# A change to a kernel

A Trainium2 kernel in raw Bass. Each change is traced through the code before it is run; then its result is given, and at the end why.

## The inputs

From the reference program:

~~~python
kernel_name = 'mk_recurrent_d1_jaxref_r8_1110f9'
~~~

The reference program's inputs, by name, type and shape:

~~~text
L0_attn_hidden_states: float32 [4, 512, 256]
L0_attn_qkv_w: float32 [3072, 256]
L0_attn_g_w: float32 [2048, 256]
L0_attn_b_w: float32 [16, 256]
L0_attn_gk_w: float32 [16, 256]
L0_attn_conv_w: float32 [3072, 4]
L0_attn_out_norm_w: float32 [128]
L0_attn_o_w: float32 [256, 2048]
L0_ffn_w1: float32 [704, 256]
L0_ffn_w2: float32 [704, 256]
L0_ffn_w3: float32 [256, 704]
~~~

## The kernel

This version passes the check below. Parts that the changes do not touch are left out, as marked.

~~~python
from contextlib import ExitStack
import concourse.bass as bass
from concourse import mybir
F32 = mybir.dt.float32
BF16 = mybir.dt.bfloat16
I32 = mybir.dt.int32
ALU = mybir.AluOpType
ACT = mybir.ActivationFunctionType
AX = mybir.AxisListType
P = 128
NB = 4
HG = 4
NC = 4
SEQ = NC * P
NG = 4
NI = NB * NG
D = 256
KD = D // P
F = 704
FM = 6
FR = F - (FM - 1) * P
NT = 2 * HG + 2
# ... lines 23 to 25 left out
C_ID, C_STR, C_ONES, C_EYE, C_NEG, C_EVEN, C_ODD = 0, 128, 256, 384, 640, 704, 705
C_ALL = 706
C_CAU, C_IND, C_THREE, C_TRI = C_ALL, C_ALL + P, C_ALL + P + HG * P, C_ALL + (2 + HG) * P
C_END = C_TRI + P
class Count:
    def __init__(self, sem, per, step=1, start=0):
        self.sem, self.per, self.step, self.start = sem, per, step, start
    def after(self, n, k):
        return (n * self.per + k) * self.step + self.start
def wait(eng, count, n, k):
    v = count.after(n, k)
    if not isinstance(v, int) or v > count.start:
        eng.wait_ge(count.sem, v)
# ... lines 39 to 61 left out
def ring():
    uses = []
    for stage in ORDER["pe"]:
        name, j, shift = parts_of(stage)
        if name in FREED:
            uses.append((stage, FREED[name][0], j if name == "QR" else j + 1, shift < 0))
        elif f"{name}{j}" in FREED:
            uses.append((f"{name}{j}", FREED[f"{name}{j}"][0], 1, False))
    return uses + [None] * (-len(uses) % BANKS)
# ... lines 71 to 83 stand in the diff
        body(2 * i + 1, 1)
        body(2 * i + 2, 0)
    body(NI - 1, 1)
    body(NI, 0)
RSQRT_STEPS = 3 + 3 * NEWTON
def rsqrt_steps(dve, sem, done, x, h, y, t):
    dve.wait_ge(sem, done)
    dve.tensor_scalar(h, x, -0.5, None, ALU.mult).then_inc(sem, 1)
    dve.tensor_scalar(y.bitcast(I32), x.bitcast(I32), 1, None, ALU.arith_shift_right).then_inc(sem, 1)
    dve.wait_ge(sem, done + 2)
    dve.tensor_scalar(y.bitcast(I32), y.bitcast(I32), -1.0, RSQRT_SEED, ALU.mult, ALU.add).then_inc(sem, 1)
    for i in range(NEWTON):
        dve.wait_ge(sem, done + 3 + 3 * i)
        dve.tensor_tensor(t, y, y, ALU.mult).then_inc(sem, 1)
        dve.wait_ge(sem, done + 4 + 3 * i)
        dve.tensor_tensor(t, t, h, ALU.mult).then_inc(sem, 1)
        dve.wait_ge(sem, done + 5 + 3 * i)
        dve.scalar_tensor_tensor(y, t, 1.5, y, ALU.add, ALU.mult).then_inc(sem, 1)
def attention_kernel(nc, x, wa, cw, bgk, wo, onw, w1t, w2t, w3t, cst, rows, diag, tri_d, out):
    ctx = ExitStack()
    with ctx:
        def sb(name, shape, dt=F32):
            return ctx.enter_context(nc.sbuf_tensor(name, shape, dt))
        def two(name, cols, dt=F32):
            return [sb(f"{name}{j}", [P, cols], dt) for j in range(2)]
        xnT = sb("xnT", [P, KD, NB * SEQ])
        acc = sb("acc", [P, NB * NC * D])
        cs = sb("cs", [P, C_ALL])
# ... lines 112 to 117 left out
        wv = sb("wv", [P, 1])
        KT, Kn, Vn = two("KT", SEQ), two("Kn", SEQ), two("Vn", SEQ)
        QT, SG, BP, PT = two("QT", 4 * SEQ), two("SG", 4 * SEQ), two("BP", 4 * SEQ), two("PT", 4 * SEQ)
        rk, eq2, so = two("rk", NC), two("eq2", 16), two("so", 16)
        wk, sR, dec = two("wk", 16), two("sR", 16), two("dec", 16)
        T, U = sb("T", [P, 4 * SEQ]), two("U", 4 * SEQ)
        OB = sb("OB", [P, 4 * SEQ])
# ... lines 125 to 131 stand in the diff
        gsb = VT
        Xf, X32, X64 = sb("Xf", [P, SEQ]), sb("X32", [P, SEQ]), sb("X64", [P, HG * 64])
        RY = sb("RY", [P, SEQ])
        S, o2 = sb("S", [P, SEQ]), sb("o2", [P, SEQ])
        Kh, OT = two("Kh", SEQ), two("OT", SEQ)
        blkB, blkU, blkt = sb("blkB", [P, 16, 16]), sb("blkU", [P, 16, 16]), sb("blkt", [P, 64])
        blkO = sb("blkO", [P, 16, 32])
        newton = [sqr[0][:, 16 * j:16 * j + 16] for j in range(4)]
        kx, fx, fo = sb("kx", [P, NC]), sb("fx", [P, 16]), sb("fo", [P, 16])
        nhalf = sb("nhalf", [P, 16])
        banks = [ctx.enter_context(nc.psum_tensor(f"bank{j}", [P, 512], F32)) for j in range(8)]
        bX, bZ, bO, bY, bS = banks[3:8]
        def sem(name):
            return ctx.enter_context(nc.semaphore(name))
# ... lines 146 to 154 left out
        X = [QT[t // 8][:, (t % 8) * D:(t % 8 + 1) * D] for t in range(16)]
# ... lines 156 to 163 left out
        with nc.Block() as block:
# ... lines 165 to 170 left out
            def _(sp):
                xv = x.rearrange("(n t p) d -> n p t d", p=P, n=2)
                for j in range(2):
                    sp.dma_start(QT[j][:, :].rearrange("p (t d) -> p t d", d=D), xv[j]).then_inc(s_x, 16)
                sp.dma_start(cs[:, :], cst[:, 0:C_ALL]).then_inc(s_c, 16)
                sp.dma_start(c0, cst[:, C_ALL:C_END]).then_inc(s_c, 16)
                sp.dma_start(bgs, bgk).then_inc(s_bg, 16)
                sp.dma_start(wv[:, :], onw).then_inc(s_bg, 16)
                for q in range(4):
                    sp.wait_ge(s_split, 5)
                    sp.dma_start(rows[q * P:(q + 1) * P], rowp[:, q]).then_inc(s_rows, 16)
                sp.wait_ge(s_rows, 64)
            @block.gpsimd
            def _(pool):
                for t in (Xf, X32, X64, HX, GX):
                    pool.memset(t[:], 0.0).then_inc(s_init, 1)
                pool.memset(acc[:, :], 0.0).then_inc(s_init, 1)
                for t in U:
                    pool.memset(t[:, :], 0.0).then_inc(s_init, 1)
                pool.memset(nhalf[:, :], -0.5).then_inc(s_init, 1)
                pool.wait_ge(s_c, 32)
                pool.wait_ge(s_init, 9)
                for c in range(NC):
                    pool.tensor_copy(GX[:, c, :], c0[:, C_IND - C_ALL:C_IND - C_ALL + 512]).then_inc(s_init, 1)
                    pool.tensor_copy(HX[:, c, :], c0[:, C_THREE - C_ALL:C_THREE - C_ALL + P]).then_inc(s_init, 1)
                pool.tensor_copy(cau[:, :], c0[:, C_CAU - C_ALL:C_CAU - C_ALL + P]).then_inc(s_init, 1)
                pool.tensor_copy(one3[:, :], c0[:, C_THREE - C_ALL:C_THREE - C_ALL + P]).then_inc(s_init, 1)
                pool.tensor_copy(idb[:, :], ident).then_inc(s_init, 1)
            @block.vector
            def _(dve):
                dve.wait_ge(s_x, 32)
                for t in range(16):
                    dve.bn_stats(bst[:, 6 * t:6 * t + 6], X[t]).then_inc(s_ln, 1)
# ... lines 204 to 211 left out
                for t in range(16):
                    if t == 0:
                        dve.wait_ge(s_ln, 33 + RSQRT_STEPS)
                    dve.tensor_scalar(X[t], X[t], mv[:, 2 * t:2 * t + 1], ty[:, t:t + 1],
                                      ALU.subtract, ALU.mult).then_inc(s_ln, 1)
                for q in range(8):
                    if q % 2:
                        dve.wait_ge(s_xt, q + 1)
                        dve.tensor_copy(xnT[:, q // 4, (q % 4) * 512:(q % 4 + 1) * 512], banks[q][:, :]).then_inc(s_xte, 1)
                dve.wait_ge(s_z, 1)
                dve.tensor_copy(zs, banks[0][:, :]).then_inc(s_zc, 1)
                dve.wait_ge(s_zc, 1)
                dve.tensor_scalar(na, zs, -1.0, None, ALU.mult).then_inc(s_zc, 1)
# ... lines 225 to 227 left out
                dve.scalar_tensor_tensor(spl, zs, 0.0, ez, ALU.min, ALU.subtract).then_inc(s_zc, 1)
                dve.wait_ge(s_zc, 3)
                sv = spl.rearrange("p (b c o) -> p b c o", b=NB, c=NC)
                for b in range(NB):
                    for dst, o, f in ((gl, 0, 1.0 / 16.0), (lb, 16, 1.0)):
                        dve.tensor_scalar(dst[:, b * 64:(b + 1) * 64].rearrange("p (g c h) -> p g c h", g=NG, c=NC),
                                          sv[:, b, :, o:o + 16].rearrange("p c (g h) -> p g c h", g=NG),
                                          f, None, ALU.mult).then_inc(s_g, 1)
                dve.wait_ge(s_eg, 2)
                dve.wait_ge(s_g, 8)
                dve.tensor_copy(Gs, banks[1][:, 0:256]).then_inc(s_g, 1)
                dve.tensor_tensor(Hs, lb, banks[1][:, 0:256], ALU.subtract).then_inc(s_g, 1)
                dve.wait_ge(s_g, 10)
                dve.tensor_tensor(Ws, Hs, banks[1][:, 256:512], ALU.add).then_inc(s_w, 1)
                dve.wait_ge(s_bg, 32)
                dve.tensor_scalar(wv[:, :], wv[:, :], 0.5, None, ALU.mult).then_inc(s_w, 1)
# ... lines 244 to 247 left out
                dve.tensor_copy(rp[0], banks[2][:, :].rearrange("p (q t) -> p q t", q=4)).then_inc(s_split, 1)
                dve.wait_ge(s_split, 1)
                dve.tensor_tensor(rf, banks[2][:, :].rearrange("p (q t) -> p q t", q=4), rp[0], ALU.subtract).then_inc(s_split, 1)
# ... lines 251 to 253 left out
                dve.tensor_tensor(rr, rf, rp[1], ALU.subtract).then_inc(s_split, 1)
# ... lines 255 to 257 left out
            def _(act):
                for q in range(0, 8, 2):
                    act.wait_ge(s_xt, q + 1)
                    act.copy(xnT[:, q // 4, (q % 4) * 512:(q % 4 + 1) * 512], banks[q][:, :]).then_inc(s_xte, 1)
                act.wait_ge(s_abs, 1)
                act.activation(ez, na, ACT.Exp).then_inc(s_exp, 1)
                act.wait_ge(s_exp, 1)
                act.activation(ez, ez, ACT.Ln, bias=1.0).then_inc(s_log, 1)
                act.wait_ge(s_cum, 1)
                act.activation(eG[:, :], banks[1][:, 0:256], ACT.Exp).then_inc(s_eg, 1)
                act.activation(eGC[:, :], banks[1][:, 256:512], ACT.Exp).then_inc(s_eg, 1)
                act.wait_ge(s_w, 1)
                act.activation(wK[:, :], Ws, ACT.Exp).then_inc(s_eg, 1)
                act.wait_ge(s_eg, 1)
                act.mul(eG[:, :], eG[:, :], -1.0).then_inc(s_eg, 1)
            @block.tensor
            def _(pe):
                pe.wait_ge(s_c, 32)
                for q in range(8):
                    kk, tq = q // 4, q % 4
                    pe.wait_ge(s_ln, 33 + RSQRT_STEPS + 4 * tq + 4)
                    for j in range(4):
                        mm = pe.transpose(banks[q][:, j * P:(j + 1) * P], X[4 * tq + j][:, kk * P:(kk + 1) * P], ident)
                    mm.then_inc(s_xt, 1)
                pe.wait_ge(s_bg, 32)
                pe.wait_ge(s_xte, 8)
                for t in range(16):
                    for kk in range(KD):
                        mm = pe.matmul(banks[0][:, 32 * t:32 * t + 32], xnT[:, kk, t * P:(t + 1) * P], bgs[:, kk, :],
                                       start=(kk == 0), stop=(kk == KD - 1))
                mm.then_inc(s_z, 1)
                pe.wait_ge(s_g, 8)
                pe.matmul(banks[1][:, 0:256], c0[:, C_TRI - C_ALL:C_TRI - C_ALL + P], gl, start=True, stop=True)
                pe.matmul(banks[1][:, 256:512], cs[:, C_ONES:C_ONES + P], gl, start=True, stop=True).then_inc(s_cum, 1)
                pe.wait_ge(s_g, 10)
# ... lines 293 to 298 stand in the diff
            gate=4, sub=32, x16=4, xm=4, z16=4, t16=4, u32=4, t32=4, x32=4, xe32=4, z32=4, u64=4, x64=4, xe64=4, z64=4, uf=4,
            ks=3, rr=3, y=4, ye=4, o=4, oe=4, su=3, s=3, kh=3, o2=4, sr=4, fx=1, nf=1, clr=3, fs=4, otp=4, ot=4,
            outp=4, acc=4).items()}
        C["outp"].start = C["clr"].start = 1
        for name, per in dict(wkv=1, wq=1, wg=1, cl=1, wol=1, rowl=6, dgw=8, dgr=1, tuw=1, ur=8).items():
# ... lines 304 to 306 left out
        def wait_bank(pe, name, n):
            j, m = RING_AT[name] - BANKS, n
            while True:
                if j < 0:
                    j, m = j + len(RING), m - 1
                    if isinstance(m, int) and m < 0:
                        return
                use = RING[j]
                here = use is not None
                if here and isinstance(m, int):
                    here = 2 <= m < NI + 2 if use[3] else m < NI
                if here:
                    wait(pe, C[use[1]], m - 2 if use[3] else m, use[2])
                    return
                j -= BANKS
        with nc.Block() as block:
            @block.tensor
            def _(pe):
                def project(n, p, t):
                    name = f"P{t}" if t < 6 else f"G{t - 6}"
                    if t in (0, 2, 6):
                        wait(pe, C[{0: "wkv", 2: "wq", 6: "wg"}[t]], n, 1)
                    wait_bank(pe, name, n)
                    for kk in range(KD):
                        mm = pe.matmul(bank(name)[:, :], wt[:, t if t < 6 else t - 4, kk, :], xnT[:, kk, bass.ds((n // NG) * SEQ, SEQ)],
                                       start=(kk == 0), stop=(kk == KD - 1))
                    mm.then_inc(C["proj"].sem, 1)
# ... lines 334 to 346 left out
                def rows_of(src, ready, k, name, done):
                    def go(n, p, _):
                        wait(pe, C[ready], n, k)
                        wait_bank(pe, name, n)
                        t = src[p] if isinstance(src, list) else src
                        for c in range(NC):
                            mm = pe.transpose(bank(name)[:, c * P:(c + 1) * P], t[:, c * P:(c + 1) * P], ident)
                        mm.then_inc(C[done].sem, 1)
# ... lines 355 to 370 left out
                def exponent(n, p, c):
                    wait(pe, C["rowl"], n, 6)
                    wait_bank(pe, f"E{c}", n)
# ... lines 374 to 376 left out
                def row_g(n, p, c):
                    wait_bank(pe, f"QR{c}", n)
                    pe.matmul(bank(f"QR{c}")[:, :], one3[:, :], GX[:, c, :], start=True, stop=True).then_inc(C["qrp"].sem, 1)
# ... lines 380 to 384 left out
                def out_t(n, p, c):
                    wait(pe, C["fs"], n, c + 1)
                    wait_bank(pe, f"OT{c}", n + 2)
# ... lines 388 to 391 left out
                def out_proj(n, p, c):
                    wait(pe, C["ot"], n, c + 1)
                    wait(pe, C["wol"], n, 1)
                    wait_bank(pe, f"OUT{c}", n + 2)
# ... lines 396 to 405 left out
                def la(n, p, c):
                    wait(pe, C["t16"], n, c + 1)
                    wait(pe, C["xe64"], n, c)
                    for h in range(HG):
                        mm = pe.matmul(pair(bX, h, 0), heads(BP[p], c)[:, h, :], half(T, c, 0, 16)[h], start=True, stop=True)
                    mm.then_inc(C["x16"].sem, 1)
# ... lines 412 to 417 stand in the diff
                def lc(n, p, c):
                    wait(pe, C["t32"], n, c + 1)
                    for h in range(HG):
                        mm = pe.matmul(pair(bX, h, 0), heads(BP[p], c)[:, h, :], half(T, c, 0, 32)[h], start=True, stop=True)
                    mm.then_inc(C["x32"].sem, 1)
                def ld(n, p, c):
# ... lines 424 to 439 left out
                def ra(n, p, c):
                    wait(pe, C["s"], n, c)
                    wait(pe, C["oe"], n, c)
                    pe.matmul(bO[:, :], KT[p][:, c * P:(c + 1) * P], S[:, :], start=True, stop=True).then_inc(C["ks"].sem, 1)
# ... lines 444 to 468 left out
                def rd(n, p, c):
                    wait(pe, C["kh"], n, c + 1)
# ... lines 471 to 478 left out
                bodies(pe, "pe", dict(
                    P=project, G=lambda n, p, t: project(n, p, t + 6), GR=gram, GT=gram_t,
                    TK=rows_of(KT, "silu", 1, "TK0", "tkp"), TV=rows_of(VT, "silu", 2, "TV0", "tvp"),
                    SK=stats_k, SQ=stats_q, E=exponent, QR=row_g, QK=qk, OT=out_t, OUT=out_proj,
                    La=la, Lb=lb_, Lc=lc, Ld=ld, Le=le, Lf=lf, Ra=ra, Rb=rb, Rc=rc, Rd=rd))
            @block.scalar
            def _(act):
                def conv_start(n, p, t):
                    if t == 0:
                        wait(act, C["cl"], n, 1)
                    wait(act, C["proj"], n, t + 1)
                    wait(act, C["silu"], n, t - 1)
                    act.copy(xr[t % 2][:, :], bank(f"P{t}")[:, :])
                    act.activation(cacc[t % 2][:, :], bank(f"P{t}")[:, :], ACT.Identity,
                                   scale=cwt[:, t, 3:4]).then_inc(C["raw"].sem, 1)
# ... lines 494 to 498 left out
                    act.activation(th[t % 2][:, :], cacc[t % 2][:, :], ACT.Tanh, scale=0.5).then_inc(C["th"].sem, 1)
# ... lines 500 to 505 left out
                    act.activation(th[h % 2][:, :], bank(f"G{h}")[:, :], ACT.Tanh, scale=0.5).then_inc(C["th"].sem, 1)
# ... lines 507 to 553 left out
                def square_q(n, p, c):
# ... lines 555 to 559 left out
                    act.activation(sqr[c % 2][:, :], QT[p][:, c * SEQ:(c + 1) * SEQ], ACT.Square).then_inc(C["sq"].sem, 1)
                def square_o(n, p, c):
                    wait(act, C["oe"], n, c + 1)
                    wait(act, C["sr"], n, c)
                    act.activation(o2[:, :], OB[:, c * SEQ:(c + 1) * SEQ], ACT.Square).then_inc(C["o2"].sem, 1)
# ... lines 565 to 570 left out
                bodies(act, "act", dict(
                    P=conv_start, H=silu_tanh, G=gate_tanh, GS=gram_scaled, TK=k_rows, TV=v_rows, E=decay,
                    SK=square_k, SQ=square_q, QR=row_decay, Lc=lc, Le=le, Lf=lf, Rb=rb, Rc=rc, Ro=square_o, FS=scale_out))
            @block.vector
            def _(dve):
                def tap(d):
                    def conv(n, p, t):
                        if d == 1:
                            wait(dve, C["raw"], n, t + 1)
# ... lines 580 to 582 left out
                        dve.scalar_tensor_tensor(a[:, d:SEQ], b[:, 0:SEQ - d], cwt[:, t, 3 - d:4 - d], a[:, d:SEQ],
                                                 ALU.mult, ALU.add).then_inc(C["conv"].sem, 1)
                    return conv
                def silu(n, p, t):
                    wait(dve, C["th"], n, t + 1)
                    if t == 0:
                        wait(dve, C["ks"], n - 2, 3)
                        dst = KT[p][:, :]
                    elif t == 1:
                        wait(dve, C["gtp"], n - 1, 1)
                        dst = VT[:, :]
                    else:
                        wait(dve, C["o"], n - 2, 4)
                        dst = QT[p][:, :].rearrange("p (c h t) -> p c h t", c=NC, h=HG)[:, :, t - 2, :]
# ... lines 597 to 599 left out
                    dve.scalar_tensor_tensor(dst, a, 1.0, b, ALU.add, ALU.mult).then_inc(C["silu"].sem, 1)
                def gate(n, p, h):
                    wait(dve, C["th"], n, 7 + h)
                    wait(dve, C["ot"], n - 2, 4)
                    dve.scalar_tensor_tensor(SG[p][:, h * SEQ:(h + 1) * SEQ], th[h % 2][:, :], 1.0, bank(f"G{h}")[:, :],
                                             ALU.add, ALU.mult).then_inc(C["gate"].sem, 1)
                def stats_k(n, p, _):
                    wait(dve, C["stat"], n, 1)
                    dve.tensor_scalar(kx[:, :], bank("SK0")[:, 0:NC], 4e-6, None, ALU.add).then_inc(C["nk"].sem, 1)
                def gram_cols(n, p, _):
# ... lines 610 to 615 left out
                    last.then_inc(C["gr"].sem, 1)
                def stats_q(n, p, _):
                    wait(dve, C["sqp"], n, 4)
                    dve.tensor_scalar(eq2[p][:, :], bank("SQ0")[:, 0:16], OUT_EPS * P, OUT_EPS * P * 4e-6,
                                      ALU.mult, ALU.add).then_inc(C["nq"].sem, 1)
                def weigh(n, p, c):
# ... lines 622 to 624 left out
                    dve.scalar_tensor_tensor(t, bank(f"QK{c}")[:, :], rk[p][:, c:c + 1], t,
                                             ALU.mult, ALU.mult).then_inc(C["pt"].sem, 1)
                def la(n, p, c):
                    wait(dve, C["x16"], n, c + 1)
                    neg = cs[:, C_NEG:C_NEG + 64].unsqueeze(1).to_broadcast([P, HG, 64])
                    dve.tensor_tensor(halves(Xf, 0, 0, 16).rearrange("p (h m) u -> p h m u", h=HG),
                                      bX[:, 0:256].rearrange("p (h m u) -> p h m u", h=HG, m=4),
                                      neg.rearrange("p h (m u) -> p h m u", m=4), ALU.mult).then_inc(C["xm"].sem, 1)
                def lt(n, p, c):
                    if c == 0:
                        wait(dve, C["ur"], n, 8)
                        wait(dve, C["clr"], n - 2, 3)
                    wait(dve, C["x64"], n - 1, c + 1)
# ... lines 638 to 643 stand in the diff
                    dve.transpose(T[:, c * SEQ:(c + 1) * SEQ], U[p][:, c * SEQ:(c + 1) * SEQ]).then_inc(C["t32"].sem, 1)
                def ld(n, p, c):
                    wait(dve, C["z32"], n, c + 1)
                    u = heads(U[p], c)
                    z = bZ[:, 0:256].rearrange("p (h m u) -> p h m u", h=HG, m=2)
                    dve.tensor_copy(u[0:32, :, 32:64], z[0:32, :, 0, :])
                    dve.transpose(heads(T, c)[32:64, :, 0:32], z[0:32, :, 0, :])
                    dve.tensor_copy(u[64:96, :, 96:128], z[64:96, :, 1, :]).then_inc(C["u64"].sem, 1)
                def ra(n, p, c):
                    wait(dve, C["ks"], n, c)
                    wait(dve, C["o"], n, c)
                    wait(dve, C["vn"], n, 1)
                    wait(dve, C["ks_"], n, 3)
                    for h in range(HG):
                        j = 4 * c + h
                        last = dve.scalar_tensor_tensor(RY[:, h * P:(h + 1) * P], bO[:, h * P:(h + 1) * P], sR[p][:, j:j + 1],
                                                        Vn[p][:, c * P:(c + 1) * P], ALU.mult, ALU.add)
                    last.then_inc(C["rr"].sem, 1)
                def rd(n, p, c):
                    wait(dve, C["su"], n, c + 1)
                    wait(dve, C["o"], n, c + 1)
                    if c == 0:
                        dve.tensor_copy(S[:, :], bS[:, :]).then_inc(C["s"].sem, 1)
                    else:
                        wait(dve, C["s"], n, c)
                        for h in range(HG):
                            j = 4 * c + h
                            s = S[:, h * P:(h + 1) * P]
                            last = dve.scalar_tensor_tensor(s, s, dec[p][:, j:j + 1], bS[:, h * P:(h + 1) * P],
                                                            ALU.mult, ALU.add)
                        last.then_inc(C["s"].sem, 1)
                def rs(n, p, c):
                    wait(dve, C["o2"], n, c + 1)
                    dve.tensor_reduce(so[p][:, 4 * c:4 * c + 4], heads(o2), AX.X, ALU.add).then_inc(C["sr"].sem, 1)
                def out_factor(n, p, _):
                    wait(dve, C["sr"], n, 4)
                    wait(dve, C["nq"], n, 1)
                    wait(dve, C["nf"], n - 1, 1)
                    dve.scalar_tensor_tensor(fx[:, :], so[p][:, :], 1.0 / P, eq2[p][:, :], ALU.mult, ALU.add).then_inc(C["fx"].sem, 1)
                def clear(n, p, _):
                    wait(dve, C["y"], n, 4)
                    u = U[p][:, :].rearrange("p (u t) -> p u t", t=P)
                    for b in range(3):
                        dve.memset(u[32 * b:32 * b + 32, :, 32 * b + 32:P], 0.0).then_inc(C["clr"].sem, 1)
                def gated(n, p, c):
                    wait(dve, C["otp"], n, c + 1)
                    wait(dve, C["outp"], n, max(c - 1, 0))
                    sg = SG[p][:, :].rearrange("p (h t) -> p h t", h=HG)[:, :, c * P:(c + 1) * P]
                    dve.scalar_tensor_tensor(heads(OT[c % 2]), bank(f"OT{c}")[:, :].rearrange("p (h t) -> p h t", h=HG),
                                             wv[:, 0:1], sg, ALU.mult, ALU.mult).then_inc(C["ot"].sem, 1)
                def add_out(n, p, c):
# ... lines 695 to 704 stand in the diff
                    wait(pool, C["e"], n, c + 1)
                    if c == 0:
                        wait(pool, C["gr"], n, 1)
                    g = gr[:, c * P:(c + 1) * P].unsqueeze(1).to_broadcast([P, HG, P])
                    pool.tensor_tensor(heads(BP[p], c), heads(PT[p], c), g, ALU.mult).then_inc(C["bp"].sem, 1)
                def q_decay(n, p, c):
# ... lines 711 to 714 left out
                    pool.tensor_tensor(q, q, gr[:, :], ALU.mult).then_inc(C["qt"].sem, 1)
                def invert_blocks(n, p, j):
# ... lines 717 to 722 left out
                    for s in range(15 - 5 * j, 10 - 5 * j, -1):
                        w = 16 - s
                        t = blkt[:, 0:s * w].rearrange("p (r t) -> p r t", r=s)
                        col = blkB[:, 0:s, s:s + 1].to_broadcast([P, s, w])
                        row = blkU[:, s:s + 1, s:16].to_broadcast([P, s, w])
                        wait(pool, sub, n, 1 + 2 * (w - 1))
                        pool.tensor_tensor(t, col, row, ALU.mult).then_inc(sub.sem, 1)
                        wait(pool, sub, n, 2 + 2 * (w - 1))
                        u = blkU[:, 0:s, s:16]
                        pool.tensor_tensor(u, u, t, ALU.subtract).then_inc(sub.sem, 1)
# ... lines 733 to 739 left out
                def norm_k(n, p, _):
# ... lines 741 to 743 left out
                    pool.tensor_tensor(rk[p][:, :], kx[:, :], nhalf[:, 0:NC], ALU.pow).then_inc(C["kn_"].sem, 1)
# ... lines 745 to 748 left out
                    pool.tensor_tensor(by(wk[p][:, :]), by(wK[:, g]), r, ALU.mult).then_inc(C["ks_"].sem, 1)
                    pool.tensor_tensor(by(sR[p][:, :]), by(eG[:, g]), r, ALU.mult).then_inc(C["ks_"].sem, 1)
                    pool.tensor_copy(dec[p][:, :], eGC[:, g]).then_inc(C["ks_"].sem, 1)
                def norm_o(n, p, _):
                    wait(pool, C["fx"], n, 1)
                    wait(pool, C["fs"], n - 1, 4)
                    pool.tensor_tensor(fo[:, :], fx[:, :], nhalf[:, :], ALU.pow).then_inc(C["nf"].sem, 1)
                def k_scaled(n, p, c):
                    wait(pool, C["ks_"], n, 3)
                    wait(pool, C["kn"], n, 1)
                    wait(pool, C["su"], n, c - 1 if c else 0)
                    k = Kn[p][:, c * P:(c + 1) * P].unsqueeze(1).to_broadcast([P, HG, P])
                    pool.tensor_tensor(heads(Kh[c % 2]), k, each(wk[p][:, 4 * c:4 * c + 4]), ALU.mult).then_inc(C["kh"].sem, 1)
                bodies(pool, "pool", dict(E=build_b, QR=q_decay, IV=invert_blocks, SK=norm_k, FN=norm_o, Rk=k_scaled))
            @block.sync
            def _(sp):
                def weights(n, name, lo, hi):
                    wait(sp, C["proj"], n - 1, 2 if lo == 0 else NT)
                    sp.dma_start(wt[:, lo:hi], wa[bass.ds(n % NG, 1), :, lo:hi].rearrange("a p t k o -> (a p) t k o")
                                 ).then_inc(C[name].sem, 16)
                def gate_weights(n):
                    wait(sp, C["proj"], n, 6)
                    sp.dma_start(wt[:, 2:6], wa[bass.ds(n % NG, 1), :, 6:NT].rearrange("a p t k o -> (a p) t k o")
                                 ).then_inc(C["wg"].sem, 16)
                def taps(n):
                    wait(sp, C["conv"], n - 1, 18)
                    sp.dma_start(cwt[:], cw[bass.ds(n % NG, 1)].rearrange("a p t i -> (a p) t i")).then_inc(C["cl"].sem, 16)
# ... lines 776 to 784 left out
                def out_weights(n):
                    wait(sp, C["outp"], n - 1, 4)
                    sp.dma_start(wot[:], wo[bass.ds(n % NG, 1)].rearrange("a p h d -> (a p) h d")).then_inc(C["wol"].sem, 16)
                def blocks_out(n, p):
                    wait(sp, C["bp"], n, 4)
                    for b in range(8):
                        src = BP[p][16 * b:16 * b + 16, :].rearrange("p (u t) -> p u t", t=P)[:, :, 16 * b:16 * b + 16]
                        dst = diag.rearrange("(u b) r t -> b r u t", b=8)[b]
                        sp.dma_start(dst, src).then_inc(C["dgw"].sem, 16)
# ... lines 794 to 801 left out
                def place_inverses(n, p):
                    wait(sp, C["y"], n - 2, 4)
                    wait(sp, C["t32"], n - 2, 4)
                    for b in range(8):
                        lo = 32 * (b // 2)
                        dst = U[p][16 * b:16 * b + 16, :].rearrange("p (u t) -> p u t", t=P)[:, :, lo:lo + 32]
                        src = tri_d.rearrange("(u b) r t -> b r u t", b=8)[b]
                        sp.dma_start(dst, src).then_inc(C["ur"].sem, 16)
# ... lines 810 to 823 left out
                out_weights(0)
                body(-1, 1)
                body(0, 0)
                with sp.Fori(0, (NI - 2) // 2) as i:
                    body(2 * i + 1, 1)
# ... lines 829 to 860 stand in the diff
                        sp.wait_ge(f_fin, t + 1 if c == 0 else t)
                        sp.dma_start(xin[c % 2], x[bass.ds(t * P, P), :]).then_inc(f_xin, 16)
                        sp.wait_ge(f_fin, t + 2)
                        sp.dma_start(out[bass.ds(t * P, P), :], fin[c % 2]).then_inc(f_st, 16)
                sp.wait_ge(f_st, 16 * NB * NC + 16)
            @block.vector
# ... lines 867 to 910 stand in the diff
                        dve.wait_ge(f_dn, b * NC + 1)
                        dve.scalar_tensor_tensor(hid[m], th[m % 2][:, :], 1.0, banks[2 + m % 2][:, :],
                                                 ALU.add, ALU.mult).then_inc(f_hid, 1)
                    for c in range(NC):
                        t = b * NC + c
                        dve.wait_ge(f_tg, t + 1)
                        dve.scalar_tensor_tensor(ug[c % 2], tg[c % 2], 1.0, banks[4 + c % 2][:, 0:D], ALU.add, ALU.mult).then_inc(f_ug, 1)
                        dve.wait_ge(f_ug, 2 * t + 2)
                        dve.scalar_tensor_tensor(ug[c % 2], ug[c % 2], 0.25, acc[:, bass.ds(t * D, D)], ALU.mult, ALU.mult).then_inc(f_ug, 1)
# ... lines 920 to 922 left out
                        dve.tensor_tensor(fin[c % 2], ug[c % 2], xin[c % 2], ALU.add).then_inc(f_fin, 1)
            @block.scalar
            def _(act):
                with act.Fori(0, NB) as b:
                    for m in range(FM):
                        act.wait_ge(f_up, b * FM + m + 1)
                        act.wait_ge(f_hid, b * FM + (m or 1))
                        act.activation(th[m % 2][:, :], banks[m % 2][:, :], ACT.Tanh, scale=0.5).then_inc(f_th, 1)
                    for c in range(NC):
                        t = b * NC + c
                        act.wait_ge(f_dn, t + 2)
                        act.wait_ge(f_ug, 2 * t - 1 if c > 0 else 2 * t + 1)
                        act.activation(tg[c % 2], banks[4 + c % 2][:, 0:D], ACT.Tanh, scale=0.25).then_inc(f_tg, 1)
# ... lines 936 to 949 stand in the diff
                            o = banks[2 * w + m % 2][:, :]
                            for kk in range(KD):
                                for a in range(3):
                                    mm = pe.matmul(o, w12[w][:, kk, m * P:(m + 1) * P], parts[a][:, kk, at],
                                                   start=(kk == 0 and a == 0), stop=(kk == KD - 1 and a == 2))
                        mm.then_inc(f_up, 1)
                    for c in range(NC):
                        t = b * NC + c
                        if c == 0:
                            pe.wait_ge(f_hid, b * FM + FM + 1)
                            pe.wait_ge(f_ug, 2 * t + 1)
# ... lines 961 to 967 stand in the diff
    import numpy as np
    p, t = np.arange(P)[:, None], np.arange(P)[None, :]
    c = np.zeros((P, C_END), np.float32)
# ... lines 971 to 984 left out
def kernel(**inputs):
# ... lines 986 to 993 left out
    order = [[16 + g, 20 + g] + [4 * g + h for h in range(HG)] for g in range(NG)]
# ... lines 995 to 1009 left out
    args["diag"] = nc.dram_tensor("diag", (P, 16, 16), F32, kind="Internal").ap()
    args["tri_d"] = nc.dram_tensor("tri_d", (P, 16, 32), F32, kind="Internal").ap()
# ... lines 1012 to 1015 left out
~~~

## The check

Each version is built for the chip and then run in the instruction-level simulator with its race detector on. The run must end, and the outputs must be finite and agree with the reference within bounds. A version can fail by a data race, a semaphore race, a deadlock, NaN or inf, wrong values, a read of memory that it has not written, or a refusal by the build. The simulator fills memory that was never written with NaN and refuses most reads of bytes that still belong to an earlier tile.

## Change 1, to the kernel above

~~~diff
--- before.py
+++ after.py
@@ -71,13 +71,15 @@
 RING = ring()
 RING_AT = {u[0]: j for j, u in enumerate(RING) if u}
 assert not any(u[3] for u in RING[-BANKS:] if u)
-def bodies(eng, name_, stages):
+def bodies(eng, name_, stages, after={}):
     def body(k, parity):
         for stage in ORDER[name_]:
             name, j, shift = parts_of(stage)
             n = k + shift
             if not (isinstance(n, int) and not 0 <= n < NI):
                 stages[name](n, (parity + shift) % 2, j)
+            elif n == NI and stage in after:
+                after[stage]()
     body(-1, 1)
     body(0, 0)
     with eng.Fori(0, (NI - 2) // 2) as i:
@@ -125,7 +127,9 @@
         wt = sb("wt", [P, 6, KD, P])
         wot = sb("wot", [P, HG, D])
         cwt = sb("cwt", [P, 6, 4])
-        xr, cacc, th = two("xr", SEQ), two("cacc", SEQ), two("th", SEQ)
+        taps4 = sb("taps4", [P, 4 * SEQ])
+        xr, cacc = ([taps4[:, (2 * a + j) * SEQ:(2 * a + j + 1) * SEQ] for j in range(2)] for a in range(2))
+        th = two("th", SEQ)
         sqr = two("sqr", SEQ)
         VT = sb("VT", [P, SEQ])
         gr = sb("gr", [P, SEQ])
@@ -293,6 +297,13 @@
                 for q, src in enumerate((Gs, Gs, Hs, Hs)):
                     mm = pe.transpose(banks[2][:, q * P:(q + 1) * P], src[:, (q % 2) * P:(q % 2 + 1) * P], ident)
                 mm.then_inc(s_rt, 1)
+        FP = FM * P
+        raw = [U[0][:, 0:KD * F], wt[:].rearrange("p t k o -> p (t k o)")[:, 0:KD * F]]
+        w3 = [t[:, j * D:(j + 1) * D] for t in (KT[0], Kn[0], Vn[0]) for j in range(2)]
+        w12 = [SG[0][:, j * KD * FP // 2:(j + 1) * KD * FP // 2].bitcast(BF16).rearrange("p (k f) -> p k f", k=KD) for j in range(2)]
+        parts = [t[:, :].bitcast(BF16).rearrange("p (k t) -> p k t", k=KD) for t in (QT[0], BP[0], PT[0])]
+        sums, thr, nthr = sqr[0][:, 0:6], sqr[0][:, 16:19], sqr[0][:, 32:35]
+        f_w, f_sum, f_q, f_lo = (sem(x) for x in ("ffn_w_loaded", "abs_sums", "ternary_steps", "split_low"))
         C = {name: Count(sem(name), per) for name, per in dict(
             proj=NT, raw=6, conv=18, th=6 + HG, silu=6, sq=5, stat=1, sqp=4, nk=1, kn_=1, ks_=3, nq=1,
             tkp=1, kn=1, tvp=1, vn=1, grp=1, gh=1, gtp=1, gr=1, ep=4, e=4, bp=4, qkp=4, pt=4, qrp=3, eq=3, qt=3,
@@ -412,6 +423,12 @@
                 def lb_(n, p, c):
                     wait(pe, C["xm"], n, c + 1)
                     wait(pe, C["uf"], n, c)
+                    if isinstance(n, int) and n == NI - 1 and c == NC - 1:
+                        pe.wait_ge(f_sum, 7)
+                        ones = cs[:, C_ONES:C_ONES + P]
+                        pe.matmul(bZ[:, 256:258], ones, sums[:, 0:2], start=True, stop=True)
+                        for j in range(2, 6):
+                            pe.matmul(bZ[:, 258:259], ones, sums[:, j:j + 1], start=(j == 2), stop=(j == 5))
                     for h in range(HG):
                         mm = pe.matmul(pair(bZ, h, 0), heads(Xf)[:, h, :], half(U[p], c, 1, 16)[h], start=True, stop=True)
                     mm.then_inc(C["z16"].sem, 1)
@@ -638,6 +655,9 @@
                     dve.transpose(T[:, c * SEQ:(c + 1) * SEQ], U[p][:, c * SEQ:(c + 1) * SEQ]).then_inc(C["t16"].sem, 1)
                 def lb_(n, p, c):
                     wait(dve, C["z16"], n, c + 1)
+                    if isinstance(n, int) and n == NI - 1 and c == NC - 1:
+                        dve.tensor_scalar(thr, bZ[:, 256:259], 0.5 / (F * D), 0.5e-8, ALU.mult, ALU.add).then_inc(f_q, 1)
+                        dve.tensor_scalar(nthr, bZ[:, 256:259], -0.5 / (F * D), -0.5e-8, ALU.mult, ALU.add).then_inc(f_q, 1)
                     dve.tensor_tensor(halves(U[p], c, 1, 16), bZ[:, 0:256].rearrange("p (g u) -> p g u", u=16),
                                       halves(U[p], c, 1, 16), ALU.add).then_inc(C["u32"].sem, 1)
                     wait(dve, C["u32"], n, c + 1)
@@ -695,10 +715,62 @@
                     wait(dve, C["outp"], n, c + 1)
                     a = acc[:, bass.ds((n // NG) * (NC * D) + c * D, D)]
                     dve.tensor_tensor(a, bank(f"OUT{c}")[:, 0:D], a, ALU.add).then_inc(C["acc"].sem, 1)
+                def abs_sums(*js):
+                    def go():
+                        if js[0] == 0:
+                            dve.memset(sums, 0.0).then_inc(f_sum, 1)
+                            dve.wait_ge(f_w, 16 * (2 + FM))
+                            dve.wait_ge(f_sum, 1)
+                        for j in js:
+                            src = raw[j] if j < 2 else (KT[0], Kn[0])[j - 2][:, :] if j < 4 else w3[4]
+                            dve.tensor_reduce(sums[:, j:j + 1], src, AX.X, ALU.add, apply_absolute_value=True).then_inc(f_sum, 1)
+                        if js[-1] == 4:
+                            dve.tensor_reduce(sums[0:FR, 5:6], w3[5][0:FR], AX.X, ALU.add, apply_absolute_value=True).then_inc(f_sum, 1)
+                    return go
+                def ternary(j):
+                    def go():
+                        if j < 2:
+                            todo = [(w12[j][:, :, 0:F], raw[j].rearrange("p (k f) -> p k f", k=KD),
+                                     taps4[:, 0:KD * F].rearrange("p (k f) -> p k f", k=KD), P)]
+                        else:
+                            todo = [(t[0:r, 0:w], t[0:r, 0:w], taps4[0:r, i * SEQ:i * SEQ + w], r) for i, (t, r, w) in enumerate(
+                                ((KT[0], P, SEQ), (Kn[0], P, SEQ), (Vn[0], P, D)))]
+                            todo.append((w3[5][0:FR], w3[5][0:FR], taps4[0:FR, 3 * SEQ:3 * SEQ + D], FR))
+                            dve.memset(w3[5][FR:P], 0.0).then_inc(f_q, 1)
+                        done = 2 + 2 * j + (j == 2)
+                        dve.wait_ge(f_q, done)
+                        for i, (dst, src, low, r) in enumerate(todo):
+                            dve.tensor_scalar(low, src, nthr[0:r, j:j + 1], None, ALU.is_lt).then_inc(f_q, 1)
+                            dve.wait_ge(f_q, done + 1 + 2 * i)
+                            dve.scalar_tensor_tensor(dst, src, thr[0:r, j:j + 1], low, ALU.is_gt, ALU.subtract).then_inc(f_q, 1)
+                    return go
+                def pads():
+                    for w in w12:
+                        dve.memset(w[:, :, F:FP], 0.0)
+                def split(q, j):
+                    b, kk = q // KD, q % KD
+                    def go():
+                        if q == 0 and j == 0:
+                            wait(dve, C["o"], NI - 2, 4)
+                            wait(dve, C["proj"], NI - 1, NT)
+                        r, part = (t[:, kk, b * SEQ:(b + 1) * SEQ] for t in (xnT, parts[j]))
+                        if j:
+                            dve.wait_ge(f_lo, 5 * q + 2 * j)
+                        dve.tensor_copy(part, r).then_inc(f_lo, 1)
+                        if j < 2:
+                            dve.wait_ge(f_lo, 5 * q + 2 * j + 1)
+                            dve.tensor_tensor(r, r, part, ALU.subtract).then_inc(f_lo, 1)
+                    return go
+                ffn = {"C" + "abc"[j] + str(q + 1): split(q, j) for q in range(5) for j in range(3)}
+                ffn.update(H2=abs_sums(0), H3=abs_sums(1), H4=abs_sums(2, 3), H5=abs_sums(4),
+                           G1=ternary(0), SQ3=ternary(1), QK0=ternary(2), QK1=pads)
                 dve.sem_inc(C["clr"].sem, 1)
                 bodies(dve, "dve", dict(
                     Ca=tap(1), Cb=tap(2), Cc=tap(3), H=silu, G=gate, SK=stats_k, GT=gram_cols, SQ=stats_q, QK=weigh,
-                    Lt=lt, La=la, Lb=lb_, Ld=ld, Ra=ra, Rd=rd, Rs=rs, FN=out_factor, CL=clear, OT=gated, OUT=add_out))
+                    Lt=lt, La=la, Lb=lb_, Ld=ld, Ra=ra, Rd=rd, Rs=rs, FN=out_factor, CL=clear, OT=gated, OUT=add_out), after=ffn)
+                for q in (5, 6, 7):
+                    for j in range(3):
+                        split(q, j)()
             @block.gpsimd
             def _(pool):
                 def build_b(n, p, c):
@@ -829,32 +901,29 @@
                     out_weights(2 * i + 1)
                     body(2 * i + 2, 0)
                     out_weights(2 * i + 2)
+                wait(sp, C["o"], NI - 2, 4)
+                wait(sp, C["y"], NI - 2, 4)
+                wait(sp, C["t32"], NI - 2, 4)
+                wait(sp, C["kh"], NI - 2, 3)
+                wait(sp, C["proj"], NI - 1, NT)
+                sp.dma_start(raw[0].rearrange("p (k f) -> p k f", k=KD), w1t.rearrange("(k p) f -> p k f", k=KD)).then_inc(f_w, 16)
+                sp.dma_start(raw[1].rearrange("p (k f) -> p k f", k=KD), w2t.rearrange("(k p) f -> p k f", k=KD)).then_inc(f_w, 16)
+                for m in range(FM):
+                    r = FR if m == FM - 1 else P
+                    sp.dma_start(w3[m][0:r], w3t[m * P:m * P + r]).then_inc(f_w, 16)
                 out_weights(NI - 1)
                 for name, m in (("wkv", 1), ("wq", 1), ("cl", 1), ("rowl", 6)):
                     wait(sp, C[name], NI, m)
-        FP = FM * P
-        raw = [QT[0][:, 0:KD * F], QT[1][:, 0:KD * F], PT[0][:, 0:5 * D], PT[0][0:FR, 5 * D:6 * D]]
-        w12 = [t[:, 0:KD * FP // 2].bitcast(BF16).rearrange("p (k f) -> p k f", k=KD) for t in (PT[1], SG[0])]
-        lowt = BP[0][:, 0:KD * F]
-        q3 = BP[1][:, 0:6 * D].rearrange("p (m d) -> p m d", m=6)
-        parts = [t[:, :].bitcast(BF16).rearrange("p (k t) -> p k t", k=KD) for t in (T, U[0], OB)]
-        hid = [QT[m // 3][:, (m % 3) * SEQ:(m % 3 + 1) * SEQ] for m in range(6)]
-        xin = [Kn[j][:, 0:D] for j in range(2)]
-        fin = [Vn[j][:, 0:D] for j in range(2)]
+        hid = [t[:, j * SEQ:(j + 1) * SEQ] for t in (QT[1], PT[1]) for j in range(3)]
+        xin, fin = (VT[:, 0:D], VT[:, D:2 * D]), (gr[:, 0:D], gr[:, D:2 * D])
         tg = [Kh[j][:, 0:D] for j in range(2)]
         ug = [OT[j][:, 0:D] for j in range(2)]
-        sums, thr, nthr = newton[0][:, 0:4], newton[1][:, 0:4], newton[2][:, 0:4]
         with nc.Block() as block:
-            f_w, f_sum, f_tot, f_q, f_lo = (sem(x) for x in ("ffn_w_loaded", "abs_sums", "abs_totals", "ternary_steps", "split_low"))
             f_up, f_th, f_hid, f_dn, f_tg = (sem(x) for x in ("up_ready", "up_tanh", "hidden_ready", "down_ready", "down_tanh"))
             f_ug, f_xin, f_fin, f_st = (sem(x) for x in ("gated_steps", "x_reloaded", "final_ready", "stored"))
             @block.sync
             def _(sp):
                 sp.sem_inc(f_st, 16)
-                sp.dma_start(raw[0].rearrange("p (k f) -> p k f", k=KD), w1t.rearrange("(k p) f -> p k f", k=KD)).then_inc(f_w, 16)
-                sp.dma_start(raw[1].rearrange("p (k f) -> p k f", k=KD), w2t.rearrange("(k p) f -> p k f", k=KD)).then_inc(f_w, 16)
-                sp.dma_start(raw[2].rearrange("p (m d) -> p m d", m=5), w3t[0:5 * P].rearrange("(m p) d -> p m d", m=5)).then_inc(f_w, 16)
-                sp.dma_start(raw[3], w3t[5 * P:F]).then_inc(f_w, 16)
                 with sp.Fori(0, NB) as b:
                     for c in range(NC):
                         t = b * NC + c
@@ -867,44 +936,6 @@
             def _(dve):
                 for x1 in (f_hid, f_ug, f_fin):
                     dve.sem_inc(x1, 1)
-                dve.wait_ge(f_w, 64)
-                dve.memset(sums, 0.0).then_inc(f_sum, 1)
-                dve.wait_ge(f_sum, 1)
-                for j in range(4):
-                    r = FR if j == 3 else P
-                    dve.tensor_reduce(sums[0:r, j:j + 1], raw[j], AX.X, ALU.add, apply_absolute_value=True).then_inc(f_sum, 1)
-                dve.wait_ge(f_tot, 1)
-                half_mean = 0.5 / (F * D)
-                dve.tensor_scalar(thr[:, 0:3], banks[0][:, 0:3], half_mean, 0.5e-8, ALU.mult, ALU.add).then_inc(f_q, 1)
-                dve.tensor_scalar(nthr[:, 0:3], banks[0][:, 0:3], -half_mean, -0.5e-8, ALU.mult, ALU.add).then_inc(f_q, 1)
-                dve.wait_ge(f_q, 2)
-                for j, (dst, rows_, src) in enumerate((
-                        (w12[0][:, :, 0:F], P, raw[0]), (w12[1][:, :, 0:F], P, raw[1]), (q3[:, 0:5], P, raw[2]), (q3[0:FR, 5], FR, raw[3]))):
-                    col = min(j, 2)
-                    low = lowt[0:rows_, 0:src.shape[1]]
-                    if j:
-                        dve.wait_ge(f_q, 2 + 2 * j)
-                    dve.tensor_scalar(low, src, nthr[0:rows_, col:col + 1], None, ALU.is_lt).then_inc(f_q, 1)
-                    dve.wait_ge(f_q, 3 + 2 * j)
-                    if j < 2:
-                        dst, src, low = (dst, *(v.rearrange("p (k f) -> p k f", k=KD) for v in (src, low)))
-                    elif j == 2:
-                        src, low = (v.rearrange("p (m d) -> p m d", m=5) for v in (src, low))
-                    dve.scalar_tensor_tensor(dst, src, thr[0:rows_, col:col + 1], low, ALU.is_gt, ALU.subtract).then_inc(f_q, 1)
-                for z in (w12[0][:, :, F:FP], w12[1][:, :, F:FP], q3[FR:P, 5]):
-                    dve.memset(z, 0.0).then_inc(f_q, 1)
-                def split(b):
-                    at = bass.ds(b * SEQ, SEQ)
-                    r = xnT[:, :, at]
-                    for j in range(3):
-                        if j:
-                            dve.wait_ge(f_lo, b * 5 + 2 * j)
-                        dve.tensor_copy(parts[j][:, :, at], r).then_inc(f_lo, 1)
-                        if j < 2:
-                            dve.wait_ge(f_lo, b * 5 + 2 * j + 1)
-                            dve.tensor_tensor(r, r, parts[j][:, :, at], ALU.subtract).then_inc(f_lo, 1)
-                for b in range(NB):
-                    split(b)
                 with dve.Fori(0, NB) as b:
                     for m in range(FM):
                         dve.wait_ge(f_th, b * FM + m + 1)
@@ -936,14 +967,9 @@
             @block.tensor
             def _(pe):
                 pe.sem_inc(f_dn, 1)
-                pe.wait_ge(f_sum, 5)
-                pe.matmul(banks[0][:, 0:2], cs[:, C_ONES:C_ONES + P], sums[:, 0:2], start=True, stop=True)
-                pe.matmul(banks[0][:, 2:3], cs[:, C_ONES:C_ONES + P], sums[:, 2:3], start=True, stop=False)
-                pe.matmul(banks[0][:, 2:3], cs[:, C_ONES:C_ONES + P], sums[:, 3:4], start=False, stop=True).then_inc(f_tot, 1)
-                pe.wait_ge(f_q, 13)
-                pe.wait_ge(f_lo, 5 * NB)
                 with pe.Fori(0, NB) as b:
                     at = bass.ds(b * SEQ, SEQ)
+                    pe.wait_ge(f_lo, 10 * b + 10)
                     for m in range(FM):
                         pe.wait_ge(f_hid, b * FM + (m or 1))
                         for w in range(2):
@@ -961,7 +987,7 @@
                         else:
                             pe.wait_ge(f_ug, 2 * t - 1)
                         for m in range(FM):
-                            mm = pe.matmul(banks[4 + c % 2][:, 0:D], hid[m][:, c * P:(c + 1) * P], q3[:, m, :],
+                            mm = pe.matmul(banks[4 + c % 2][:, 0:D], hid[m][:, c * P:(c + 1) * P], w3[m],
                                            start=(m == 0), stop=(m == FM - 1))
                         mm.then_inc(f_dn, 1)
 def constants():
~~~

### Trace

1. Hunks in order.
- `bodies(..., after={})` runs a hook when `n == NI` (16).
- `xr`, `cacc` become views of `taps4`, the same 4*SEQ columns.
- `raw`, `w3`, `w12`, `parts`, `sums`, `thr`, `nthr` are placed in `U[0]`, `wt`, `KT[0]`, `Kn[0]`, `Vn[0]`, `SG[0]`, `QT[0]`, `BP[0]`, `PT[0]`, `sqr[0]`. `f_w`, `f_sum`, `f_q`, `f_lo` are created earlier.
- PE `lb_` at n=15, c=3 adds five matmuls into `bZ[:, 256:259]`. DVE `lb_` reads them into `thr`, `nthr`.
- DVE hooks: `abs_sums`, `ternary`, `pads`, `split`, then a tail for q=5..7.
- SP: eight weight DMAs after its loop, behind five waits.
- Last block: loads, sums, ternary and split leave; buffers are renamed; PE waits `10 * b + 10`.

2. Space. `taps4` replaces four SEQ-wide tensors, so nothing grows. `raw[0]` has 1408 of `U[0]`'s 2048 columns. `raw[1]` has 1408 of `wt`'s 6*2*128 = 1536. `w12` is 2*768 = 1536 fp32 columns of `SG[0]`'s 2048. `parts` are 4096 bf16 columns viewed as 2 by 2048. All fit.

3. `f_sum`. The memset gives 1, H2 gives 2, H3 gives 3, H4 gives 5, H5 adds two for 7. PE waits for 7, the full count.

4. `f_q`. `lb_` leaves 2. `ternary(0)` waits 2, then 3, ending at 4. `ternary(1)` waits 4, then 5, ending at 6. `ternary(2)` adds the memset for 7, and `done` = 2+4+1 = 7. Its items wait 8, 10, 12, 14 and the count ends at 15. The numbers hold.

5. `f_lo`. For q=0 the steps give 1 (copy), 2 (subtract, after wait 1), 3 (copy, after wait 2), 4 (after wait 3), 5 (after wait 4). For q=7, j=2 waits 39 and ends at 40. The PE wait at b=3 is 40, and 10 at b=0 covers both kk. The removed `pe.wait_ge(f_q, 13)` leaves ternary and pads ordered by the boundary between the Blocks, the same boundary the old FFN block used for its inputs. The new PE wait on `f_lo` is extra.

6. Does the extra sum in `bZ` disturb its neighbour? It waits `uf` for the previous chunk, and the columns start at 256, beyond the 0:256 used by `bZ` products. The Trainium skill's PSUM page says a first matmul clears the written-bits of the whole bank in its quadrants. Column 258's group is opened at j=2 and closed at j=5 before the next start. The later products start afresh and clear bits, not data. DVE reads 256:259 after `z16`, issued after the sums on PE, whose matmuls complete in order. Closed.

7. Hook placement. `silu(n)` waits `C["o"], n - 2, 4`, so running an H hook with its f_w wait at that place is consistent with the old order if R(14) precedes it. `ORDER` is left out, so whether `Ca1`'s hook waits for `o(14)` ahead of DVE's own `ra(14)`, or `G1` stands ahead of `lb_(15,3)`, cannot be decided.

8. `split` rewrites `xnT`, whose last reader is projection 15. `wait(dve, C["proj"], NI - 1, NT)` closes that. `QT[0]`, `BP[0]` and `PT[0]` belong to parity 0, last head 14, and `o(14,4)` follows their matmul uses. That holds on the printed lines.

9. `raw[0]` into `U[0]`. SP waits `C["y"], NI - 2, 4` and `C["t32"], NI - 2, 4`, the same pair as `place_inverses`. Who else touches `U[0]` for head 14? `clear(14)` does: it waits `C["y"], n, 4`, then runs `dve.memset(u[32 * b:32 * b + 32, :, 32 * b + 32:P], 0.0)`. In `place_inverses` the missing wait on `clr` does no harm: it writes columns `lo:lo + 32` of row group b, while `clear` writes from `32 * b + 32` onward, so the two are disjoint. `raw[0]` is different. It covers columns 0:1408 of every partition, so for b=0 columns 32:128 of each of the first 11 units are in both writes.

10. Does another SP wait order `clear(14)` first? `o(14,4)` comes from PE, whose inputs from DVE include `rr` up to `ra(14,3)`. `y(14,4)` itself depends on `rr`, and `clear` needs `y(14,4)`, so `clear` is later than all of those on DVE. `kh` comes from Pool and waits on `su`. `t32` is earlier. Whether another wait, such as `proj(15, NT)`, carries it through a ring bank freed by a later DVE stage needs `ORDER`, which is not printed. On the printed lines the memset may start at `y(14,4)`, and the DMA does not wait for it.

11. `raw[1]` into `wt`. At the end SP does `wait(sp, C[name], NI, m)` for `wkv` and `wq`: (16*1+1)*16 = 272, or 17 loads each. So the loads for n=16 were issued, by a body inside the loop. Those bytes are `wt[:, 0:2]` and `wt[:, 2:6]`. `weights(16, "wq", ...)` waits `proj(15, NT)`, is issued, and nobody consumes it, since PE has no head 16.

12. Then SP waits `o`, `y`, `t32`, `kh` for 14 and `proj(15, NT)`. None of these follows from completion of `wkv(16)` or `wq(16)`. The printed wait for them stands after the `raw[1]` DMA. Does the shared queue order two writes? The Trainium skill's DMA page says DMAs are not ordered by sharing an engine or queue; only the full completion count shows the data has landed. So `wq(16)`, up to its last bytes, and `raw[1]` write the same 1408 columns with nothing between them. If the older load lands late, `abs_sums(1)` and `ternary(1)` read head weights instead of `w2t`. A wait inside the unprinted SP body would have to follow the final `wq` load to close this; none is printed.

13. Remaining buffers. `Kn[0]` and `Vn[0]` are read for head 14 by Pool, DVE and PE; `kh(14,3)` and `o(14,4)` cover them. `KT[0]` is read by `ra` on PE, before `o`. In the last block `hid` takes `QT[1]` and `PT[1]`, and `xin`, `fin` take `VT` and `gr`, idle after the boundary.

14. Weighing. Counts and spaces hold. Two unordered pairs remain. The DMA pair on `wt` follows from the 17-load count and the late wait. The `U[0]` pair follows from waits that suited a disjoint write. Both are write against write with no ordering line, met near the end of the head loop. A deadlock through the hidden `ORDER` is less supported. The forecast is a data race, with some doubt over whether the detector treats DMAs of one queue as ordered and over hidden lines.

Verdict before the run: it fails with a data race (chance of passing: 32 in 100).

### Result

The version failed with a data race.

~~~text
RaceCondition: Single-core race (core 0)
WRITE(wt) without proper synchronization with prior op WRITE(wt) that updates wq_dma to 272, but this WRITE only waited on wq_dma >= 256. Both are SDMA packets (numbered per (queue, engine) ring, over the whole run, in the order their producers registered them): prior is packets on HWDGE queue of SP (qSPDynamicHW) engines 0,1,2,3,4,5,6,7,8,9,10,11,12,13,14,15 (#480 on engine 0); current is packets on HWDGE queue of SP (qSPDynamicHW) engines 0,1,2,3,4,5,6,7,8,9,10,11,12,13,14,15 (#483 on engine 0): same ring (engine 0), but no packet from #480 up to (not including) #483 carries DMB or WB, and a [cut]
Prior Instruction I-5304 :  SP DMACopy out=[dt.float32@wt_set+512:[[1536, 128], [1, 1024]], R64[SP_bcreg0_lo:SP_bcreg0_hi]] in=[dt.float32@in_wa_set:R[SP_tmp_5302][[2560, 128], [1, 1024]], R64[SP_bcreg0_lo:SP_bcreg0_hi]] queue=qSPDynamicHW mode=Copy oob_is_err=True cce_op=AluOpType.bypass single_packet=False ant_dge_precooked=True  update:S[wq_dma]+=16
Current Instruction I-5321 :  SP DMACopy out=[dt.float32@wt_set:[[1536, 128], [704, 2], [1, 704]]] in=[dt.float32@in_w2t_set:[[704, 128], [90112, 2], [1, 704]]] queue=qSPDynamicHW mode=Copy oob_is_err=True cce_op=AluOpType.bypass single_packet=False ant_dge_precooked=True  update:S[ffn_w_loaded]+=16
~~~

## Trying a fix

Step 12 found this: the prior I-5304 raises `wq_dma` to 272, while I-5321, the `raw[1]` load, waited only for 256. SP must first await 272 on `wq`, and likewise `wkv`. Steps 9 and 10 name the sibling on `U[0]`: `raw[0]` needs `clr` of head 14.

~~~diff
--- before.py
+++ after.py
@@ -906,4 +906,7 @@
                 wait(sp, C["t32"], NI - 2, 4)
                 wait(sp, C["kh"], NI - 2, 3)
+                wait(sp, C["clr"], NI - 2, 3)
+                wait(sp, C["wkv"], NI, 1)
+                wait(sp, C["wq"], NI, 1)
                 wait(sp, C["proj"], NI - 1, NT)
                 sp.dma_start(raw[0].rearrange("p (k f) -> p k f", k=KD), w1t.rearrange("(k p) f -> p k f", k=KD)).then_inc(f_w, 16)
~~~

Both head loads into `wt` were issued before these waits, so the counts of 272 arrive and the overwrite is ordered. The `clr` wait is for 14 * 3 + 3 + 1 = 46. Its risk is a deadlock: if the left-out `ORDER` puts `clear(14)` behind the H2 hook, DVE waits on `f_w` while SP waits on `clr`. That order seems less likely than a clear before the hooks. A later race may still be hidden. Chance of passing: 62 in 100.

The patched version deadlocked.

~~~text
DeadlockException: Deadlock detected!
simulate(): machine quiescent with 34 timeline(s) still parked — deadlock:
  core 0 I-1986: parked on DeviceAcquire { device: Engine { engine: PE, component: WAIT_STAGE }, role: OTHER, parts: DeviceParts { mask: 65535, mode: 0 } }
  core 0 I-1986: parked on SemWait { wait: SyncWait { sync_type: semaphore, id: 158, ant_name: Some("t32"), wait_mode: sem_ge_imm, wait_value: Some(64), wait_reg: None }, receive_overhead_ns: 29 }
  core 0 I-1987: parked on DeviceAcquire { device: Engine { engine: PE, component: WAIT_STAGE }, role: OTHER, parts: DeviceParts { mask: 65535, mode: 0 } }
  core 0 I-1988: parked on DeviceAcquire { device: Engine { engine: PE, component: WAIT_STAGE }, role: OTHER, parts: DeviceParts { mask: 65535, mode: 0 } }
[cut]
~~~

### A second try, on top of the first

The report shows no race and a deadlock that the first fault hid. PE's I-1986 awaits `t32` at 64, which is 15 * 4 + 4: the wait of `lc(15,3)`. PE runs `lb_(15,3)` first, behind `f_sum` at 7, so the weights landed and the added SP waits, `clr` included, passed. The report is cut and DVE's place is not shown. On DVE the missing `t32` step follows `lb_(15,3)`, the only place that brings `f_q` to 2. `ternary(0)` waits for that 2 on the same queue, from hook `G1`; likely the left-out `ORDER` puts G1, or SQ3 or QK0 after it, ahead of `lb_(15,3)`. DVE then waits for itself. The repair must run the ternary steps after `lb_(15,3)`; the printed tail behind `bodies` guarantees this whatever `ORDER` holds.

~~~diff
--- before.py
+++ after.py
@@ -763,10 +763,12 @@
                     return go
                 ffn = {"C" + "abc"[j] + str(q + 1): split(q, j) for q in range(5) for j in range(3)}
-                ffn.update(H2=abs_sums(0), H3=abs_sums(1), H4=abs_sums(2, 3), H5=abs_sums(4),
-                           G1=ternary(0), SQ3=ternary(1), QK0=ternary(2), QK1=pads)
+                ffn.update(H2=abs_sums(0), H3=abs_sums(1), H4=abs_sums(2, 3), H5=abs_sums(4))
                 dve.sem_inc(C["clr"].sem, 1)
                 bodies(dve, "dve", dict(
                     Ca=tap(1), Cb=tap(2), Cc=tap(3), H=silu, G=gate, SK=stats_k, GT=gram_cols, SQ=stats_q, QK=weigh,
                     Lt=lt, La=la, Lb=lb_, Ld=ld, Ra=ra, Rd=rd, Rs=rs, FN=out_factor, CL=clear, OT=gated, OUT=add_out), after=ffn)
+                for j in range(3):
+                    ternary(j)()
+                pads()
                 for q in (5, 6, 7):
                     for j in range(3):
~~~

In the tail `f_q` is already bound for 2, and the three calls run in the order 0, 1, 2, so the counts run 2, 4, 6, 15. `taps4`, `SG[0]` and the raw weights stay untouched by head 15, which uses parity 1. The Block boundary still precedes the PE reads. The risk is that DVE stands at another wait in the cut report, or that a further race on a reused buffer appears. Chance of passing: 72 in 100.

The patched version passed the check.

The pass, not run on a chip, confirms that both faults are cured and that the kept `clr` wait can be met. It does not show that wait to be needed. The place of `G1` is a guess at `ORDER`, and the cut report does not show where DVE stood. The missing `t32` step does not follow `lb_(15,3)`: it is the last instruction printed in it, after the two threshold instructions. "stay untouched by head 15" is false: its convolutions use `taps4` and its projections `wt`, only earlier. The patch gives up overlapping the ternary steps with the last heads; moving `pads`, which awaits no `f_q`, adds needless order.

## Why change 1 failed

The rule for the first fault is on the DMA page of the Trainium skill: a queue or ring does not order two DMAs' writes; only the full completion count shows that data has landed. Before the change, `raw[1]` lay in `QT[1]` and was loaded in the next Block, behind SP's final waits.

A chip can be harmed too: a late packet of head 16's load can overwrite part of `w2t` (not run).

The second fault falls under another rule: an engine that takes its queue in order must not wait for a count that only its own later instruction raises. Before the change, the two threshold instructions and the ternary steps stood one after the other in the FFN Block, so the wait for 2 always had its increments in front of it. The change split them between `lb_` and the hooks, whose places `ORDER` sets.

The trace in hindsight. The race was found before the run; steps 11 and 12 decided it, and step 14 ranked it. Step 12 is false in one count: "`wq(16)`, up to its last bytes, and `raw[1]` write the same 1408 columns". `wq(16)` writes 512:1536, so the overlap is 896; 1408 needs `wkv(16)` as well. The other counts recompute: 7, 15, 40, 272.

Step 11 inferred the load from the final wait, since SP's body is left out; I-5304 confirms it. The doubt about the detector and a shared queue is settled for these two writes: it counts them unordered.

Step 14 called a deadlock through `ORDER` less supported, yet one stood behind the race. Step 7 had named its likely form, `G1` ahead of `lb_(15,3)`, while step 4 checked only the totals of `f_q`, not which instruction comes first. The patched version passes with the ternary hooks moved, which fits that form but does not show which hook blocked.

The pair of steps 9 and 10, `clear(14)` against `raw[0]`, was named by no message. The patched version orders it by the `clr` wait. Whether the pair was already ordered stays open.

To carry over. When a buffer filled by prefetch DMAs is reused after the loop, find every load still aimed at it, also one that nobody consumes, and check that its full completion count is ordered before the new use, even when that is a DMA on the same queue. When work moves into hooks, check also that no wait stands ahead of an increment that it needs from its own engine.
